# A change to a kernel

A Trainium2 kernel in raw Bass. Each change is traced through the code before it is run; then its result is given, and at the end why.

## The inputs

From the reference program:

~~~python
kernel_name = 'mk_seq_preln_d1_jaxref_r4_5ae320'
_drawn_inputs = setup_inputs
def setup_inputs(seed: int=0):
    np.random.seed(seed)
    _w = jnp.asarray
    def _L0_attn_setup():
        import jax, jax.numpy as jnp
        import numpy as np
        B, N, DIM, H, DH = (1, 512, 256, 16, 64)
        EPS = 0.001
        def _split_heads(t):
            b, n, _ = t.shape
            return t.reshape(b, n, H, DH).transpose(0, 2, 1, 3)
        key = jax.random.key(seed)
        ks = jax.random.split(key, 6)
        x = jax.random.normal(ks[0], (B, N, DIM), dtype=jnp.float32)
        scale = 1.0 / np.sqrt(DIM)
        Wq = jax.random.normal(ks[1], (DIM, H * DH), dtype=jnp.float32) * scale
        Wk = jax.random.normal(ks[2], (DIM, H * DH), dtype=jnp.float32) * scale
        Wv = jax.random.normal(ks[3], (DIM, H * DH), dtype=jnp.float32) * scale
        Wo = jax.random.normal(ks[4], (H * DH, DIM), dtype=jnp.float32) * (1.0 / np.sqrt(H * DH))
        bo = jax.random.normal(ks[5], (DIM,), dtype=jnp.float32) * 0.01
        return {'x': x, 'Wq': Wq, 'Wk': Wk, 'Wv': Wv, 'Wo': Wo, 'bo': bo}
    _L0_attn_in = _L0_attn_setup()
    def _L0_ffn_setup():
        import jax, jax.numpy as jnp
        import numpy as np
        BLOCK = 16
        _GRID = jnp.array([0.0, 0.5, 1.0, 1.5, 2.0, 3.0, 4.0, 6.0], dtype=jnp.float32)
        _MID = jnp.array([0.25, 0.75, 1.25, 1.75, 2.5, 3.5, 5.0], dtype=jnp.float32)
        def fp4_quant_dequant(x):
            shape = x.shape
            xb = x.reshape(shape[:-1] + (shape[-1] // BLOCK, BLOCK))
            scale = jnp.max(jnp.abs(xb), axis=-1, keepdims=True) / 6.0
            scale = jnp.maximum(scale, jnp.float32(1e-12))
            xn = xb / scale
            idx = jnp.searchsorted(_MID, jnp.abs(xn))
            q = _GRID[idx] * jnp.sign(xn) * scale
            return q.reshape(shape)
        def fp4_linear(x, w):
            xq = fp4_quant_dequant(x)
            wq = fp4_quant_dequant(w)
            return jnp.einsum('bsk,nk->bsn', xq, wq)
        key = jax.random.key(seed)
        k1, k2, k3, k4 = jax.random.split(key, 4)
        H, I = (256, 704)
        x = jax.random.normal(k1, (4, 1024, H), dtype=jnp.float32)
        w_gate = jax.random.normal(k2, (I, H), dtype=jnp.float32) * 0.02
        w_up = jax.random.normal(k3, (I, H), dtype=jnp.float32) * 0.02
        w_down = jax.random.normal(k4, (H, I), dtype=jnp.float32) * 0.02
        return {'x': x, 'w_gate': w_gate, 'w_up': w_up, 'w_down': w_down}
    _L0_ffn_in = _L0_ffn_setup()
    _d = {'L0_attn_x': _L0_attn_in['x'], 'L0_attn_Wq': _L0_attn_in['Wq'], 'L0_attn_Wk': _L0_attn_in['Wk'], 'L0_attn_Wv': _L0_attn_in['Wv'], 'L0_attn_Wo': _L0_attn_in['Wo'], 'L0_attn_bo': _L0_attn_in['bo'], 'L0_ffn_w_gate': _L0_ffn_in['w_gate'], 'L0_ffn_w_up': _L0_ffn_in['w_up'], 'L0_ffn_w_down': _L0_ffn_in['w_down']}
    _x0 = _d['L0_attn_x']
    _d['L0_attn_x'] = jax.random.normal(jax.random.fold_in(jax.random.key(seed), 1), (16, 512, 256), dtype=_x0.dtype)
    del _x0
    return _d
def setup_inputs(seed=0):
    import zlib
    import numpy as np
    out = dict(_drawn_inputs(seed))
    spreads = {}
    factors = {'L0_attn_bo': 5.269}
    for name, (base, spread) in spreads.items():
        noise = np.random.default_rng([zlib.crc32(name.encode()), seed]).standard_normal(out[name].shape)
        drawn = base * np.exp(spread * noise) if base else spread * noise
        out[name] = jnp.asarray(drawn.astype(out[name].dtype))
    for name, factor in factors.items():
        out[name] = (out[name] * factor).astype(out[name].dtype)
    return out
~~~

## The kernel

This version passes the check below. Parts that the changes do not touch are left out, as marked.

~~~python
from contextlib import ExitStack
import concourse.bass as bass
from concourse import mybir
ALU = mybir.AluOpType
ACT = mybir.ActivationFunctionType
AX = mybir.AxisListType
F32 = mybir.dt.float32
F32R = mybir.dt.float32r
I32 = mybir.dt.int32
BF16 = mybir.dt.bfloat16
P = 128
HALF = 2
# ... lines 13 to 19 left out
class Banks:
    def __init__(self, table):
        self.table = table
        self.last = {}
    def take(self, pe, key, seq, sem, value):
        k = self.table[key]
        if k in self.last:
            was, count, at = self.last[k]
            pe.wait_ge(was, count(at))
        self.last[k] = (sem, value, seq)
        return k
def in_turn(keys, banks):
    return {key: n % banks for n, key in enumerate(keys)}
def build_program(nc, x, Wq, Wk, Wv, Wo, bo, w_gate, w_up, w_down, out):
    SEQS, N, DIM = x.shape
    INNER = Wq.shape[1]
    FFN = w_gate.shape[0]
    DH = 64
    HEADS = INNER // DH
    PAIRS = HEADS // 2
    CHUNKS = N // P
    UNITS = CHUNKS // HALF
    ALL_CHUNKS = SEQS * CHUNKS
    ALL_HALVES = SEQS * UNITS
    KD = DIM // P
    KI = INNER // P
    KF = -(-FFN // P)
    FPAD = KF * P
    FH = FFN // 2
    VW = DH + 1
# ... lines 50 to 56 left out
    with ExitStack() as ctx:
        def sb(name, shape, dt=F32):
            return ctx.enter_context(nc.sbuf_tensor(name, shape, dt))
        def sem(name):
            return ctx.enter_context(nc.semaphore(name))
        def sems(name, n):
            return [sem(f"{name}{k}") for k in range(n)]
        wqk_hi, wqk_lo = sb("wqk_hi", [P, KD, 2 * INNER], F32R), sb("wqk_lo", [P, KD, 2 * INNER], F32R)
        wv_hi, wv_lo = sb("wv_hi", [P, KD, INNER], F32R), sb("wv_lo", [P, KD, INNER], F32R)
# ... lines 66 to 82 left out
        xT_hi, xT_lo = sb("xT_hi", [P, KD, HALF, 3 * DH], F32R), sb("xT_lo", [P, KD, HALF, 3 * DH], F32R)
        qkT = sb("qkT", [P, 2 * PAIRS, HALF * P])
# ... lines 85 to 87 left out
        state = sb("state", [P, PAIRS, VW])
# ... lines 89 to 96 left out
        xn2 = sb("xn2", [P, DIM])
        x_amax, x_scale, x_inv = sb("x_amax", [P, XB]), sb("x_scale", [P, XB]), sb("x_inv", [P, XB])
        x_scaled, x_square = sb("x_scaled", [P, DIM]), sb("x_square", [P, DIM], BF16)
        xq = sb("xq", [P, DIM])
        xqT_hi, xqT_lo = sb("xqT_hi", [P, KD, P], F32R), sb("xqT_lo", [P, KD, P], F32R)
        silu = sb("silu", [P, 2, FH])
# ... lines 103 to 107 left out
        hq = sb("hq", [P, FPAD])
        hqT_hi, hqT_lo = sb("hqT_hi", [P, KF, P], F32R), sb("hqT_lo", [P, KF, P], F32R)
# ... lines 110 to 115 stand in the diff
            sem("wv_hi_ready"), sem("attn_w_hi"), sem("attn_w_ready"), sem("wo_w_ready"))
        bias_loaded = sem("bias_loaded")
        ffn_w_loaded = sems("ffn_w_loaded", 3)
        ffn_w_step = sem("ffn_w_step")
        ffn_w_square, ffn_w_grid = sem("ffn_w_square"), sem("ffn_w_grid")
# ... lines 121 to 127 stand in the diff
        x_bias_ready = sem("x_bias_ready")
        xT_turned, xT_hi_ready, xT_ready = sem("xT_turned"), sem("xT_hi_ready"), sem("xT_ready")
        qk_projected, qk_relu, qk_ready = sem("qk_projected"), sem("qk_relu"), sem("qk_ready")
        v_projected, v_ready = sem("v_projected"), sem("v_ready")
        scores_done, probs_ready = sem("scores_done"), sem("probs_ready")
        kv_early_done, state_mid_ready = sem("kv_early_done"), sem("state_mid_ready")
        late_keys_done = sem("late_keys_done")
        k_turned, k_ready = sem("k_turned"), sem("k_ready")
        crossed_done = sem("crossed_done")
        av_done, den_ready, attn_ready = sem("av_done"), sem("den_ready"), sem("attn_ready")
        kv_done, state_ready = sem("kv_done"), sem("state_ready")
        attn_turned, attnT_hi_ready, attnT_ready = sem("attn_turned"), sem("attnT_hi_ready"), sem("attnT_ready")
        wo_done, x2_ready = sem("wo_done"), sem("x2_ready")
        ln2_stats, ln2_mean, ln2_var, ln2_rstd, ln2_shift, xn2_ready = (
            sem("ln2_stats"), sem("ln2_mean"), sem("ln2_var"), sem("ln2_rstd"), sem("ln2_shift"), sem("xn2_ready"))
        x_amax_ready, x_scale_ready, x_inv_ready, x_scaled_ready = (
            sem("x_amax_ready"), sem("x_scale_ready"), sem("x_inv_ready"), sem("x_scaled_ready"))
        x_square_ready, x_round, x_grid_ready, xq_ready = (
            sem("x_square_ready"), sem("x_round"), sem("x_grid_ready"), sem("xq_ready"))
        xq_turned, xqT_hi_ready, xqT_ready = sem("xq_turned"), sem("xqT_hi_ready"), sem("xqT_ready")
        gate_done, up_done = sem("gate_done"), sem("up_done")
        silu_ready, hid_ready = sem("silu_ready"), sem("hid_ready")
        h_amax_ready, h_scale_ready, h_inv_ready, h_scaled_ready = (
            sem("h_amax_ready"), sem("h_scale_ready"), sem("h_inv_ready"), sem("h_scaled_ready"))
        h_square_ready, h_round, h_grid_ready, hq_ready = (
            sem("h_square_ready"), sem("h_round"), sem("h_grid_ready"), sem("hq_ready"))
        hq_turned, hqT_hi_ready, hqT_ready = sem("hq_turned"), sem("hqT_hi_ready"), sem("hqT_ready")
        down_done, out_ready = sem("down_done"), sem("out_ready")
# ... lines 156 to 169 left out
        for c in range(CHUNKS):
            odd, update = c % 2 == 1, c < CHUNKS - 1
            keys += [("none", "c", c)] * (c == 2) + [("late_kv", c, n) for n in range(2) if c]
            keys += [("x", c, 0)] * (not odd) + [("scores", c, n) for n in range(2 if update else 4)]
            keys += [("k", c, n) for n in range(2) if update] + [("xq", c, 0)]
            keys += [("v", c, n) for n in range(2)] + [("kv", c, n) for n in range(2) if update]
            keys += [("av", c, n) for n in range(4)]
            for n in range(2):
                keys += [("qk", c, 2 * n), ("qk", c, 2 * n + 1)] * odd + [("hq", c, n)]
            for n in range(2):
# ... lines 180 to 185 stand in the diff
        for key in keys:
            if key[0] in ("av", "kv", "late_kv") and key[2] % 2 == 0 and len(spread) % 8 == 7:
# ... lines 188 to 190 left out
        bank_of = {**in_turn(first, 8), **in_turn(spread, 8)}
        def key_rows(pair, late):
            at = DH * ((pair >= PAIRS // 2) != late)
            return slice(at, at + DH)
        def query_rows(pair, late):
            at = DH * ((pair % 2 == 1) != late)
            return slice(at, at + DH)
        def probs_cols(pair, odd, late):
            at = 512 * odd + (2 * (pair % (PAIRS // 2)) + late) * DH
            return slice(at, at + DH)
        def early_cols(pair):
            at = pair % 2 * 3 * DH
            return slice(at, at + DH)
        def late_cols(pair):
            at = pair % 2 * 3 * DH + (1 + pair // (PAIRS // 2)) * DH
            return slice(at, at + DH)
        probs_banks = probs[:, 0:4 * 6 * DH].rearrange("p (n t) -> p n t", n=4)
        state_mid = probs[:, 1024:1024 + PAIRS * VW].rearrange("p (n e) -> p n e", e=VW)
        def key_order(pair):
            return slice(DH, 3 * DH) if pair >= PAIRS // 2 else slice(0, P)
        def key_cols(t, pair, late):
            at = t * P + DH * ((pair >= PAIRS // 2) != late)
            return slice(at, at + DH)
# ... lines 214 to 228 stand in the diff
            if which == "down":
                return [
                    ([(kt * P, kt - k0) for kt in range(k0, k1)], (wd_hi, wd_lo),
                     (slice(k0, k1), slice(j * P, (j + 1) * P)), lambda t, n=k1 - k0: t[:, 0:n, :])
                    for k0, k1 in HQ_GROUPS
                ]
            lo, hi = 2 * j * P, min((2 * j + 2) * P, FFN)
# ... lines 236 to 245 left out
        attn_weights = [
# ... lines 247 to 255 left out
        def _(sp):
# ... lines 257 to 267 left out
            def load_attn_weight(n):
                sp.dma_start(attn_weights[n][0], rows[n]).then_inc(attn_w_loaded[n], 16)
            def load_ffn_weight(n):
                which, j, _ = ffn_jobs[n]
# ... lines 272 to 282 left out
                else:
                    sp.wait_ge(cleared, 1)
# ... lines 285 to 293 left out
            sp.dma_start(bias_row[:], bo.rearrange("(a d) -> a d", a=1).broadcast_to([P, DIM])
                         ).then_inc(bias_loaded, 16)
# ... lines 296 to 308 left out
        def _(pe):
            banks = Banks(bank_of)
            def product(dst, lhs_at, rhs_at, k_tiles, first=False, last=False):
                for kt in range(k_tiles):
                    at = pe.matmul(dst, lhs_at(kt), rhs_at(kt), start=first and kt == 0,
                                   stop=last and kt == k_tiles - 1)
                return at
            def turn_x(b, c, u):
                pe.wait_ge(xn_ready, u + 1)
                k = banks.take(pe, ("x", c, 0), b, xT_ready, lambda b: 2 * (UNITS * b + c // 2 + 1) + 1 if c != "first" else 1)
                for kt in range(KD):
# ... lines 320 to 337 stand in the diff
                            ).then_inc(v_projected, 1)
            def project_qk(b, c, u, n0, n1):
                pe.wait_ge(xT_ready, 2 * u + 2)
                for n in range(n0, n1):
# ... lines 342 to 350 stand in the diff
                    last.then_inc(qk_projected, 1)
            def scores(b, c, g, u):
                t = c % 2
                pe.wait_ge(qk_ready, PAIRS * u + 4)
                to = [banks.take(pe, ("scores", c, odd), b, probs_ready,
                                 lambda b, odd=odd: 4 * (CHUNKS * b + c) + 2 * odd + 2) for odd in range(2)]
                for j in range(HALF_PAIRS):
                    if j == 2:
                        pe.wait_ge(qk_ready, PAIRS * (u + 1))
                    for late in (False, True):
                        for pair in (j, j + HALF_PAIRS):
                            at = t * P + late * DH
                            for odd in range(2):
                                rows = slice(DH * odd, DH * odd + DH)
                                cols = probs_cols(pair, 0, late)
# ... lines 366 to 369 left out
            def last_scores(b, c, g, u):
                t = c % 2
                for n in range(2):
                    pe.wait_ge(qk_ready, PAIRS * u + 4 * (n + 1))
                    to = [banks.take(pe, ("scores", c, 2 * n + odd), b, probs_ready,
                                        lambda b, m=2 * n + odd: 4 * (CHUNKS * b + c) + m + 1) for odd in range(2)]
                    for j in (2 * n, 2 * n + 1):
                        for pair in (j, j + PAIRS // 2):
                            step = 1 + pair // (PAIRS // 2)
                            cols = slice(j % 2 * 3, j % 2 * 3 + 1 + step, step)
                            for odd in range(2):
                                rows = slice(DH * odd, DH * odd + DH)
                                dst = bank[to[odd]][key_rows(pair, False), 0:6 * DH].rearrange(
# ... lines 383 to 415 left out
            def attend(b, c, g, u):
                pe.wait_ge(v_ready, 4 * (u + 1))
# ... lines 418 to 465 left out
            def last_attend(b, c, g, u):
                pe.wait_ge(v_ready, 4 * (u + 1))
# ... lines 468 to 511 left out
            def project_out(b, c, g):
                k = banks.take(pe, ("wo", c, 0), b, x2_ready, lambda b: CHUNKS * b + c + 1)
                dst = bank[k][:, 0:DIM]
# ... lines 515 to 526 left out
            def gate_up(b, c, g, half):
                cols = slice(half * FH, (half + 1) * FH)
                pe.wait_ge(xqT_hi_ready, g + 1)
                for s, (w_hi, w_lo, done, used) in enumerate(((wg_hi, wg_lo, gate_done, silu_ready),
# ... lines 531 to 533 left out
                    dst = bank[k][:, 0:FH]
# ... lines 535 to 539 left out
            def turn_hq(b, c, g, n):
# ... lines 541 to 543 left out
                for kt in range(k0, k1):
                    last = pe.transpose(turn[k][:, kt - k0, :], hq[:, kt * P:(kt + 1) * P], ident[:])
                last.then_inc(hq_turned, 1)
            def down(b, c, g):
                k = banks.take(pe, ("down", c, 0), b, out_ready, lambda b: CHUNKS * b + c - 2)
                dst = bank[k][:, 0:DIM]
                pe.wait_ge(hqT_hi_ready, 2 * (g + 1))
                product(dst, lambda kt: hqT_hi[:, kt, :], lambda kt: wd_hi[:, kt, :], KF, first=True)
                product(dst, lambda kt: hqT_hi[:, kt, :], lambda kt: wd_lo[:, kt, :], KF)
# ... lines 553 to 565 stand in the diff
                    for m, (blocks, *_) in enumerate(ffn_turns(ffn_jobs[job])):
                        m += first_turn_of(job)
                        k = banks.take(pe, W_BANKS[m], 0, ffn_w_ready, lambda b, m=m: m + 1)
                        for col, place in blocks:
                            last = pe.transpose(turn[k][:, place, :], hq[:, col:col + P], ident[:])
                        last.then_inc(ffn_w_turned, 1)
            def step(b, c):
                g, u = CHUNKS * b + c, UNITS * b + c // 2
                now, gated, downed = exists(g, ALL_CHUNKS), exists(g - 2, ALL_CHUNKS), exists(g - 3, ALL_CHUNKS)
                following = exists(u + 1, ALL_HALVES)
                project = c % 2 == 1 and now and following
# ... lines 577 to 582 stand in the diff
                        turn_hq(b, c, g - 3, n)
                if now:
                    if c:
                        late_keys(b, c)
                    if c < CHUNKS - 1:
                        scores(b, c, g, u)
# ... lines 589 to 596 left out
                if now:
                    if following:
                        project_v(b, c, u + 1, c % 2)
                    if c < CHUNKS - 1:
                        attend(b, c, g, u)
# ... lines 602 to 608 stand in the diff
                    if project:
                        project_qk(b, c, u + 1, 2 * n, 2 * n + 2)
                    if downed and (following or not gated):
                        turn_hq(b, c, g - 3, n)
                turn_weights(jobs_at(g, "project"))
                for n in range(2):
                    if gated:
                        gate_up(b, c, g - 2, n)
# ... lines 617 to 620 left out
                        turn_hq(b, c, g - 3, n)
                if project:
# ... lines 623 to 628 stand in the diff
                    project_out(b, c, g)
                turn_weights(jobs_at(g, "end"))
            run_steps(step)
        @block.scalar
        def _(act):
            def flat(t):
                return t.rearrange("p j t -> p (j t)")
            def evacuate_v(c, u, t, par, first=0):
                for n in range(2):
                    act.wait_ge(v_projected, 4 * u + 2 * t + n + 1)
                    act.activation(v1[par][:, t, n * 8:n * 8 + 8, 0:DH],
# ... lines 640 to 646 stand in the diff
            def high_x(c, u):
                act.wait_ge(xT_turned, u + 1)
                to, got = xT_hi[:].rearrange("p k h t -> p (k h) t"), turn[bank_of["x", c, 0]]
                act.activation(to[:, :, 0:P], got[:], ACT.Copy).then_inc(xT_hi_ready, 1)
                act.wait_ge(xT_hi_ready, 2 * u + 1)
                act.activation(to[:, :, P:3 * DH], to[:, :, 0:DH].bitcast(F32), ACT.Copy).then_inc(xT_hi_ready, 1)
            def high_weight(n):
                src, hi, _ = attn_weights[n]
                act.wait_ge(attn_w_loaded[n], 16)
                act.activation(hi, src, ACT.Copy).then_inc(attn_w_hi, 1)
            def high_ffn_weights(jobs):
                for job in jobs:
                    for m, (_, (hi, _), (rows, cols), part) in enumerate(ffn_turns(ffn_jobs[job])):
                        m += first_turn_of(job)
                        act.wait_ge(ffn_w_turned, m + 1)
                        act.activation(hi[:, rows, cols], part(turn[bank_of[W_BANKS[m]]]),
                                       ACT.Copy).then_inc(ffn_w_hi, 1)
            def normalize_x(u, par):
                act.wait_ge(ln1_shift, u + 1)
                for t in range(HALF):
# ... lines 667 to 669 left out
            def square_weights(job):
                act.wait_ge(ffn_w_step, 4 * job + 4)
# ... lines 672 to 694 stand in the diff
                    act.wait_ge(xq_turned, g - 1)
                    act.activation(flat(xqT_hi[:]), flat(turn[bank_of["xq", c, 0]][:, 0:KD, :]),
                                   ACT.Copy).then_inc(xqT_hi_ready, 1)
                def silu_of(half):
                    act.wait_ge(gate_done, 2 * (g - 2) + half + 1)
                    act.wait_ge(hid_ready, 2 * (g - 3) + half + 1)
                    act.activation(silu[:, half, :], bank[bank_of["gate_up", c, 2 * half]][:, 0:FH],
                                   ACT.Silu).then_inc(silu_ready, 1)
# ... lines 703 to 734 left out
            def step(b, c):
                g, u = CHUNKS * b + c, UNITS * b + c // 2
                now, normed = exists(g, ALL_CHUNKS), exists(g - 1, ALL_CHUNKS)
                gated, downed = exists(g - 2, ALL_CHUNKS), exists(g - 3, ALL_CHUNKS)
                following = exists(u + 1, ALL_HALVES)
                project = c % 2 == 1 and now and following
# ... lines 741 to 748 left out
                def high_hq(n):
                    k0, k1 = HQ_GROUPS[n]
                    act.wait_ge(hq_turned, 2 * (g - 3) + n + 1)
                    act.activation(flat(hqT_hi[:, k0:k1, :]), flat(turn[bank_of["hq", c, n]][:, 0:k1 - k0, :]),
                                   ACT.Copy).then_inc(hqT_hi_ready, 1)
                def high_xq():
                    act.wait_ge(xq_turned, g - 1)
                    act.activation(flat(xqT_hi[:]), flat(turn[bank_of["xq", c, 0]][:, 0:KD, :]),
# ... lines 757 to 762 stand in the diff
                        high_hq(n)
                if now and c < CHUNKS - 1:
                    for n in range(2):
                        act.wait_ge(k_turned, 2 * ((CHUNKS - 1) * b + c) + n + 1)
                        act.activation(k_tok[:, n * 512:(n + 1) * 512], flat(turn[bank_of["k", c, n]][:]),
# ... lines 768 to 774 stand in the diff
                    act.wait_ge(ln2_shift, g)
                    act.activation(xn2[:], x2[:, (c - 1) % CHUNKS, :], ACT.Identity, bias=shift2[:],
# ... lines 777 to 779 left out
                if normed:
# ... lines 781 to 798 stand in the diff
                for half in range(2):
                    if gated:
# ... lines 801 to 803 left out
                        act.activation(silu[:, half, :], bank[bank_of["gate_up", c, 2 * half]][:, 0:FH],
# ... lines 805 to 815 stand in the diff
                                   ).then_inc(h_square_ready, 1)
                if c % 2 == 1 and now and exists(u + 2, ALL_HALVES):
                    normalize_x(u + 2, c // 2)
                high_ffn_weights(jobs_at(g, "end"))
            run_steps(step)
        @block.gpsimd
        def _(pool):
# ... lines 823 to 852 left out
            def add_bias(u, par):
                pool.wait_ge(x_loaded[par], 16 * (u // 2 + 1))
                if u >= 2:
                    pool.wait_ge(x2_ready, 2 * u - 2)
                pool.tensor_tensor(x_bias[par][:], x_in[par][:],
                                   bias_row[:].rearrange("p (a d) -> p a d", a=1).broadcast_to([P, HALF, DIM]),
                                   ALU.add).then_inc(x_bias_ready, 1)
# ... lines 860 to 867 left out
            def scale_weights(jobs):
                for job in jobs:
                    cols = ffn_jobs[job][2]
                    nb = cols // FP4_BLOCK
                    pool.wait_ge(ffn_w_grid, 2 * job + 2)
                    if job:
                        pool.wait_ge(ffn_w_turned, first_turn_of(job))
# ... lines 875 to 917 stand in the diff
                    if g == 1:
                        scale_weights((5,))
# ... lines 920 to 923 left out
                if project:
# ... lines 925 to 934 left out
        def _(dve):
# ... lines 936 to 941 left out
            def low(dst, src, hi, sem, value, done):
                dve.wait_ge(sem, value)
                dve.tensor_tensor(dst, src, hi.bitcast(F32), ALU.subtract).then_inc(done, 1)
# ... lines 945 to 958 left out
            def low_x(c, u):
                hi, lo = (t[:].rearrange("p k h t -> p (k h) t") for t in (xT_hi, xT_lo))
                got = turn[bank_of["x", c, 0]]
                low(lo[:, :, 0:P], got[:], hi[:, :, 0:P], xT_hi_ready, 2 * u + 1, xT_ready)
                dve.wait_ge(xT_ready, 2 * u + 1)
                dve.tensor_copy(lo[:, :, P:3 * DH], lo[:, :, 0:DH].bitcast(F32)).then_inc(xT_ready, 1)
            def round_begin(amax, scale, inv, src, sem, value, amax_ready, scale_ready, inv_ready, g):
                dve.wait_ge(sem, value)
# ... lines 967 to 972 left out
            def round_scale(scaled, src, inv, n, inv_ready, scaled_ready, g):
                dve.wait_ge(inv_ready, g + 1)
                dve.scalar_tensor_tensor(blocks(scaled), blocks(src), -TIE_DOWN, each(inv, n, FP4_BLOCK), ALU.mult,
                                         ALU.mult).then_inc(scaled_ready, 1)
            def round_end(scaled, square, square_ready, chain, done, g):
                dve.wait_ge(square_ready, g + 1)
                dve.scalar_tensor_tensor(scaled, square, SQUARE_SHIFT, scaled, ALU.add, ALU.add).then_inc(chain, 1)
# ... lines 980 to 987 stand in the diff
            last.then_inc(cleared, 1)
# ... lines 989 to 991 left out
            for n in (0, 1):
# ... lines 993 to 1000 stand in the diff
                src, hi, lo = attn_weights[n]
                low(lo, src, hi, attn_w_hi, n - 1, attn_w_ready)
            def quantize_begin(job):
                cols = ffn_jobs[job][2]
                nb = cols // FP4_BLOCK
                tile = w_stage[job % 3][:, 0:cols]
                amax, scale, inv = h_amax[:, 0:nb], w_scales[job % 4][:, 0:nb], h_inv[:, 0:nb]
                at = 4 * job
                dve.wait_ge(ffn_w_loaded[job % 3], sum(
                    32 if ffn_jobs[n][0] != "down" and (2 * ffn_jobs[n][1] + 2) * P > FFN else 16
                    for n in range(job % 3, job + 1, 3)))
                dve.tensor_reduce(amax, blocks(tile), AX.X, ALU.max, apply_absolute_value=True
                                  ).then_inc(ffn_w_step, 1)
                dve.wait_ge(ffn_w_step, at + 1)
                if job >= 4:
                    dve.wait_ge(ffn_w_quantized, job - 3)
                dve.tensor_scalar(scale, amax, -1 / 6, -SCALE_FLOOR, ALU.mult, ALU.min).then_inc(ffn_w_step, 1)
                dve.wait_ge(ffn_w_step, at + 2)
                dve.reciprocal(inv, scale).then_inc(ffn_w_step, 1)
                dve.wait_ge(ffn_w_step, at + 3)
                dve.scalar_tensor_tensor(blocks(tile), blocks(tile), -TIE_DOWN, each(inv, nb, FP4_BLOCK), ALU.mult,
                                         ALU.mult).then_inc(ffn_w_step, 1)
            def quantize_end(job):
                cols = ffn_jobs[job][2]
                tile, square = w_stage[job % 3][:, 0:cols], w_square[:, job % 2, 0:cols]
                dve.wait_ge(ffn_w_square, job + 1)
                dve.scalar_tensor_tensor(tile, square, SQUARE_SHIFT, tile, ALU.add, ALU.add).then_inc(ffn_w_grid, 1)
                dve.wait_ge(ffn_w_grid, 2 * job + 1)
                dve.scalar_tensor_tensor(tile, square, SQUARE_SHIFT, tile, ALU.add, ALU.subtract
                                         ).then_inc(ffn_w_grid, 1)
            def low_ffn_weights(jobs):
                for job in jobs:
                    for m, (_, (hi, lo), (rows, cols), part) in enumerate(ffn_turns(ffn_jobs[job])):
                        m += first_turn_of(job)
                        low(lo[:, rows, cols], part(turn[bank_of[W_BANKS[m]]]), hi[:, rows, cols],
                            ffn_w_hi, m + 1, ffn_w_ready)
# ... lines 1037 to 1051 stand in the diff
                gated, downed = exists(g - 2, ALL_CHUNKS), exists(g - 3, ALL_CHUNKS)
                par = c // 2
                def is_step(n):
                    return g == n
# ... lines 1056 to 1112 left out
                def begin_x():
                    round_begin(x_amax[:], x_scale[:], x_inv[:], xn2[:], xn2_ready, g, x_amax_ready,
                                x_scale_ready, x_inv_ready, g - 1)
                    round_scale(x_scaled[:], xn2[:], x_inv[:], XB, x_inv_ready, x_scaled_ready, g - 1)
# ... lines 1117 to 1134 left out
                if not now:
# ... lines 1136 to 1160 left out
                            low_hq(n)
                        residual()
# ... lines 1163 to 1168 stand in the diff
                        low_hq(n)
                if now and c:
                    add_late()
                if normed:
# ... lines 1173 to 1175 left out
                if normed:
                    variance()
# ... lines 1178 to 1199 stand in the diff
                    round_h(g - 3)
                if now:
                    normalize(0)
# ... lines 1203 to 1217 stand in the diff
                        gated_by_silu(half)
# ... lines 1219 to 1227 stand in the diff
                    ln1_begin(u + 2, par)
                    dve.wait_ge(ln1_stats, u + 3)
# ... lines 1230 to 1235 left out
                if now:
                    dve.wait_ge(wo_done, g + 1)
                    dve.wait_ge(x_bias_ready, u + 1)
                    dve.tensor_tensor(x2[:, c, :], bank[bank_of["wo", c, 0]][:, 0:DIM], x_bias[par][:, c % 2, :],
# ... lines 1240 to 1247 stand in the diff
        "L0_ffn_w_gate", "L0_ffn_w_up", "L0_ffn_w_down"]
def kernel(**inputs):
# ... lines 1250 to 1263 left out
~~~

## The check

Each version is built for the chip and then run in the instruction-level simulator with its race detector on. The run must end, and the outputs must be finite and agree with the reference within bounds. A version can fail by a data race, a semaphore race, a deadlock, NaN or inf, wrong values, a read of memory that it has not written, or a refusal by the build. The simulator fills memory that was never written with NaN and refuses most reads of bytes that still belong to an earlier tile. The race detector takes semaphore waits and drains, with what follows from them, as order. Queue order serves between TensorE's matmuls and transposes, except in the row-tile case below; on another engine it does not order a compute instruction's write after an earlier compute instruction's read, whatever the distance. It also counts as data races, when nothing orders them, two engines on one PSUM bank and 32-partition quadrant, reads included; two matmuls from different row tiles of one tiling mode into one bank and quadrant; and two Pool instructions in which different Q7 cores both read or both write the same 16 partitions, the cores being counted from each operand's start partition. A wait on an engine's compute instruction covers its earlier compute instructions. Most reads of SBUF or PSUM bytes last written under another tensor's name are refused, padding included.

## Change 1, to the kernel above

~~~diff
--- before.py
+++ after.py
@@ -110,6 +110,7 @@
         out_sb = sb("out_sb", [P, 2, DIM])
         banks_all = ctx.enter_context(nc.psum_tensor("bank", [P, 8, 512], F32))
         bank = [banks_all[:, k, :] for k in range(8)]
+        state_flat = state[:].rearrange("p n e -> p (n e)")
         turn = [t.rearrange("p (j t) -> p j t", t=P) for t in bank]
         attn_w_loaded = sems("attn_w_loaded", 6)
         wv_hi_ready, attn_w_hi, attn_w_ready, wo_w_ready = (
@@ -121,7 +122,7 @@
         ffn_w_quantized = sem("ffn_w_quantized")
         ffn_w_turned, ffn_w_hi, ffn_w_ready = sem("ffn_w_turned"), sem("ffn_w_hi"), sem("ffn_w_ready")
         zeroed, masked, constants_ready = sem("zeroed"), sem("masked"), sem("constants_ready")
-        cleared = sem("cleared")
+        cleared, state_cleared = sem("cleared"), sem("state_cleared")
         x_loaded = sems("x_loaded", 2)
         ln1_stats, ln1_mean, ln1_var, ln1_rstd, ln1_shift, xn_ready = (
             sem("ln1_stats"), sem("ln1_mean"), sem("ln1_var"), sem("ln1_rstd"), sem("ln1_shift"), sem("xn_ready"))
@@ -180,6 +181,9 @@
                 keys += [("gate_up", c, 2 * n), ("gate_up", c, 2 * n + 1), ("attn", c, n)]
             keys += [("qk", c, n) for n in range(4, PAIRS) if odd] + [("down", c, 0), ("wo", c, 0)]
         QK_ORDER = [0, 4, 2, 6, 1, 5, 3, 7]
+        FIRST_QK_ORDER = [0, 2, 4, 6, 1, 3, 5, 7]
+        def qk_tile(u, n):
+            return (QK_ORDER if u else FIRST_QK_ORDER)[n]
         first = [("x", "first", 0)] + [("v", "first", n) for n in range(2 * HALF)]
         first += [("qk", "first", n) for n in range(PAIRS)]
         spread = []
@@ -214,15 +218,15 @@
         ffn_jobs = [(which, j, 2 * DIM) for which in ("gate", "up") for j in range(KF // 2)]
         GATE_UP_JOBS = len(ffn_jobs)
         ffn_jobs += [("down", r, FFN) for r in range(KD)]
-        JOBS_AT = {(0, "attend"): (0,), (0, "update"): (1,), (0, "end"): (2,), (1, "scores"): (3,),
-                   (1, "project"): (4,), (1, "end"): (5,), (2, "update"): (6,), (2, "end"): (7,)}
+        JOBS_AT = {(0, "begin"): (0,), (0, "attend"): (1,), (0, "out"): (2,), (1, "scores"): (3,),
+                   (1, "project"): (4,), (1, "out"): (5,), (2, "attend"): (6,), (2, "end"): (7,)}
         def jobs_at(g, place):
             return JOBS_AT.get((g, place), ())
         def first_turn_of(job):
             return job if job < GATE_UP_JOBS else GATE_UP_JOBS + (job - GATE_UP_JOBS) * len(HQ_GROUPS)
         w_scales = [h_scale[:], w_scale[:, 0, :], w_scale[:, 1, :], w_scale[:, 2, :]]
         w_stage = [hid[:], silu[:].rearrange("p h f -> p (h f)"), h_scaled[:]]
-        W_BANKS = [("hq", 0, 0), ("hq", 0, 1), ("gate_up", 0, 2), ("xq", 1, 0), ("gate_up", 1, 0), ("gate_up", 1, 2),
+        W_BANKS = [("xq", 0, 0), ("gate_up", 0, 0), ("gate_up", 0, 1), ("xq", 1, 0), ("hq", 1, 0), ("hq", 1, 0),
                    ("hq", 2, 0), ("hq", 2, 1), ("hq", 2, 0), ("hq", 2, 1)]
         def ffn_turns(job):
             which, j, _ = job
@@ -320,18 +324,37 @@
                     for t in range(HALF):
                         last = pe.transpose(turn[k][:, kt * HALF + t, :], xn[:, t, kt * P:(kt + 1) * P], ident[:])
                 last.then_inc(xT_turned, 1)
-            def project_v(b, c, u, t, first=0):
+            def project_first_v():
+                pe.wait_ge(wv_hi_ready, 2)
+                dst = {}
+                for n in range(2):
+                    pe.wait_ge(xT_hi_ready, n + 1)
+                    cols, at = slice(n * 512, (n + 1) * 512), key_order(n * PAIRS // 2)
+                    for t in range(HALF):
+                        k = banks.take(pe, ("v", "first", 2 * t + n), 0, v_ready, lambda b, t=t, n=n: 2 * t + n + 1)
+                        dst[t, n] = bank[k][:]
+                        product(dst[t, n], lambda kt: xT_hi[:, kt, t, at], lambda kt: wv_hi[:, kt, cols], KD,
+                                first=True)
+                pe.wait_ge(attn_w_ready, 2)
+                for n in range(2):
+                    cols, at = slice(n * 512, (n + 1) * 512), key_order(n * PAIRS // 2)
+                    for t in range(HALF):
+                        product(dst[t, n], lambda kt: xT_hi[:, kt, t, at], lambda kt: wv_lo[:, kt, cols], KD)
+                for t in range(HALF):
+                    for n in range(2):
+                        pe.wait_ge(xT_ready, n + 1)
+                        cols, at = slice(n * 512, (n + 1) * 512), key_order(n * PAIRS // 2)
+                        product(dst[t, n], lambda kt: xT_lo[:, kt, t, at], lambda kt: wv_hi[:, kt, cols], KD, last=True
+                                ).then_inc(v_projected, 1)
+            def project_v(b, c, u, t):
                 for n in range(2):
                     pe.wait_ge(xT_hi_ready, 2 * u + n + 1)
                     cols = slice(n * 512, (n + 1) * 512)
-                    k = banks.take(pe, ("v", c, first + n), b, v_ready,
-                                   lambda b, n=n: 4 * (UNITS * b + c // 2 + 1) + 2 * t + n + 1 if c != "first"
-                                   else 2 * t + n + 1)
+                    k = banks.take(pe, ("v", c, n), b, v_ready,
+                                   lambda b, n=n: 4 * (UNITS * b + c // 2 + 1) + 2 * t + n + 1)
                     dst = bank[k][:]
                     at = key_order(n * PAIRS // 2)
                     product(dst, lambda kt: xT_hi[:, kt, t, at], lambda kt: wv_hi[:, kt, cols], KD, first=True)
-                    if c == "first" and not t:
-                        pe.wait_ge(attn_w_ready, 2)
                     product(dst, lambda kt: xT_hi[:, kt, t, at], lambda kt: wv_lo[:, kt, cols], KD)
                     pe.wait_ge(xT_ready, 2 * u + n + 1)
                     product(dst, lambda kt: xT_lo[:, kt, t, at], lambda kt: wv_hi[:, kt, cols], KD, last=True
@@ -342,9 +365,10 @@
                     k = banks.take(pe, ("qk", c, n), b, qk_relu,
                                    lambda b, n=n: PAIRS * (UNITS * b + c // 2 + 1) + n + 1 if c != "first" else n + 1)
                     for s in range(2):
-                        at = slice((2 * QK_ORDER[n] + s) * P, (2 * QK_ORDER[n] + s + 1) * P)
+                        m = 2 * qk_tile(u, n) + s
+                        at = slice(m * P, (m + 1) * P)
                         dst = bank[k][:, s * HALF * P:(s + 1) * HALF * P]
-                        to = key_order(max(2 * QK_ORDER[n] + s - PAIRS, 0))
+                        to = key_order(max(m - PAIRS, 0))
                         product(dst, lambda kt: wqk_hi[:, kt, at], lambda kt: xT_hi[:, kt, :, to], KD, first=True)
                         product(dst, lambda kt: wqk_lo[:, kt, at], lambda kt: xT_hi[:, kt, :, to], KD)
                         last = product(dst, lambda kt: wqk_hi[:, kt, at], lambda kt: xT_lo[:, kt, :, to], KD, last=True)
@@ -553,13 +577,20 @@
                 pe.wait_ge(hqT_ready, 2 * (g + 1))
                 product(dst, lambda kt: hqT_lo[:, kt, :], lambda kt: wd_hi[:, kt, :], KF, last=True
                         ).then_inc(down_done, 1)
+            def idle_products(n, cols):
+                for _ in range(n):
+                    pe.matmul(bank[bank_of["qk", "first", 2]][:, 0:cols], state_flat[:, 0:P], state_flat[:, 0:cols],
+                              start=True, stop=True)
+            pe.wait_ge(state_cleared, 1)
+            idle_products(3, 512)
             pe.wait_ge(constants_ready, 6)
             turn_x(0, "first", 0)
-            pe.wait_ge(wv_hi_ready, 2)
-            for t in range(HALF):
-                project_v(0, "first", 0, t, 2 * t)
+            idle_products(2, 256)
+            project_first_v()
+            pe.wait_ge(attn_w_ready, 3)
+            project_qk(0, "first", 0, 0, 2)
             pe.wait_ge(attn_w_ready, 4)
-            project_qk(0, "first", 0, 0, PAIRS)
+            project_qk(0, "first", 0, 2, PAIRS)
             def turn_weights(jobs):
                 for job in jobs:
                     pe.wait_ge(ffn_w_quantized, job + 1)
@@ -577,6 +608,7 @@
                 last = now and not following
                 if c % 2 == 0 and following:
                     turn_x(b, c, u + 1)
+                turn_weights(jobs_at(g, "begin"))
                 if last:
                     turn_xq(b, c, g - 2)
                     for n in range(2):
@@ -602,7 +634,6 @@
                     else:
                         last_attend(b, c, g, u)
                 turn_weights(jobs_at(g, "attend"))
-                turn_weights(jobs_at(g, "update"))
                 if g in (2, 3):
                     pe.wait_ge(ffn_w_ready, first_turn_of(GATE_UP_JOBS if g == 2 else len(ffn_jobs)))
                 for n in range(2):
@@ -623,6 +654,7 @@
                     project_qk(b, c, u + 1, 4, PAIRS)
                 if downed and not last:
                     down(b, c, g - 3)
+                turn_weights(jobs_at(g, "out"))
                 if now:
                     if g == 0:
                         pe.wait_ge(wo_w_ready, 2)
@@ -640,7 +672,7 @@
                                    bank[bank_of["v", c, first + n]][:].rearrange("p (h e) -> p h e", e=DH),
                                    ACT.Copy).then_inc(v_ready, 1)
             def relu_qk(c, u, n):
-                m = QK_ORDER[n]
+                m = qk_tile(u, n)
                 act.wait_ge(qk_projected, PAIRS * u + n + 1)
                 act.activation(flat(qkT[:, 2 * m:2 * m + 2, :]), bank[bank_of["qk", c, n]][:], ACT.Relu
                                ).then_inc(qk_relu, 1)
@@ -672,23 +704,26 @@
                 cols = ffn_jobs[job][2]
                 act.activation(w_square[:, job % 2, 0:cols], w_stage[job % 3][:, 0:cols], ACT.Square,
                                scale=SQUARE_SCALE).then_inc(ffn_w_square, 1)
+            act.wait_ge(state_cleared, 1)
+            act.activation(silu[0:1, 0, 0:1], state_flat[0:1, 0:1], ACT.Silu)
             normalize_x(0, 0)
             high_x("first", 0)
-            for n in range(2, 6):
+            for n in range(2, 4):
                 high_weight(n)
             for t in range(HALF):
                 evacuate_v("first", 0, t, 0, 2 * t)
+            for n in range(2):
+                relu_qk("first", 0, n)
+                high_weight(4 + n)
             normalize_x(1, 1)
-            for n in range(3):
+            for n in range(2, 4):
                 relu_qk("first", 0, n)
             square_weights(0)
-            for n in range(3, 5):
+            for n in range(4, 6):
                 relu_qk("first", 0, n)
             square_weights(1)
-            for n in range(5, 7):
+            for n in range(6, PAIRS):
                 relu_qk("first", 0, n)
-            square_weights(2)
-            relu_qk("first", 0, 7)
             def tail(b, c):
                 g = CHUNKS * b + c
                 def high_xq():
@@ -757,6 +792,7 @@
                                    ACT.Copy).then_inc(xqT_hi_ready, 1)
                 if c % 2 == 0 and following:
                     high_x(c, u + 1)
+                high_ffn_weights(jobs_at(g, "begin"))
                 if last:
                     high_xq()
                     for n in range(2):
@@ -768,7 +804,7 @@
                                        ACT.Copy).then_inc(k_ready, 1)
                 high_ffn_weights(jobs_at(g, "scores"))
                 if g == 0:
-                    square_weights(3)
+                    square_weights(2)
                 if gated and not last:
                     high_xq()
                 if normed:
@@ -781,18 +817,17 @@
                     act.wait_ge(x_scaled_ready, g)
                     act.activation(x_square[:], x_scaled[:], ACT.Square, scale=SQUARE_SCALE
                                    ).then_inc(x_square_ready, 1)
+                if g == 1:
+                    square_weights(4)
                 high_ffn_weights(jobs_at(g, "attend"))
-                high_ffn_weights(jobs_at(g, "update"))
-                if g == 1:
-                    square_weights(5)
                 for n in range(2):
                     if project:
                         relu_qk(c, u + 1, 2 * n)
                         relu_qk(c, u + 1, 2 * n + 1)
                     if downed and not last:
                         high_hq(n)
-                    if g == 1 and n == 1:
-                        square_weights(6)
+                    if g == 1 and n == 0:
+                        square_weights(5)
                 high_ffn_weights(jobs_at(g, "project"))
                 if g == 2:
                     act.wait_ge(ffn_w_quantized, len(ffn_jobs))
@@ -805,11 +840,16 @@
                                        ACT.Silu).then_inc(silu_ready, 1)
                     if now:
                         high_attn(half)
+                if g == 0:
+                    square_weights(3)
                 if project:
                     for n in range(4, PAIRS):
                         relu_qk(c, u + 1, n)
-                if g < 2:
-                    square_weights(4 if g == 0 else 7)
+                        if g == 1 and n == 5:
+                            square_weights(6)
+                high_ffn_weights(jobs_at(g, "out"))
+                if g == 1:
+                    square_weights(7)
                 if gated:
                     act.wait_ge(h_scaled_ready, g - 1)
                     act.activation(h_square[:], h_scaled[:], ACT.Square, scale=SQUARE_SCALE
@@ -875,43 +915,45 @@
                     pool.tensor_tensor(blocks(hq[:, 0:cols], nb), blocks(w_stage[job % 3][:, 0:cols], nb),
                                        each(w_scales[job % 4][:, 0:nb], nb), ALU.mult).then_inc(ffn_w_quantized, 1)
             def add_eps(u, n):
-                at = qkT[:, 2 * QK_ORDER[n]:2 * QK_ORDER[n] + 2, :].rearrange("p j t -> p (j t)")
+                m = qk_tile(u, n)
+                at = qkT[:, 2 * m:2 * m + 2, :].rearrange("p j t -> p (j t)")
                 pool.wait_ge(qk_relu, PAIRS * u + n + 1)
                 pool.tensor_scalar(at, at, QK_EPS, 1.0, ALU.add, ALU.mult).then_inc(qk_ready, 1)
             rstd_1(0)
             rstd_1(1)
-            for n in range(5):
+            for n in range(6):
                 add_eps(0, n)
             scale_weights((0,))
-            for n in range(5, PAIRS):
+            for n in range(6, PAIRS):
                 add_eps(0, n)
-            pool.wait_ge(bias_loaded, 16)
-            add_bias(0, 0)
             def step(b, c):
                 g, u = CHUNKS * b + c, UNITS * b + c // 2
                 project = c % 2 == 1 and exists(g, ALL_CHUNKS) and exists(u + 1, ALL_HALVES)
                 if g == 0:
-                    scale_weights((1, 2))
+                    scale_weights((1,))
+                    pool.wait_ge(bias_loaded, 16)
+                    add_bias(0, 0)
+                    scale_weights((2,))
                 if exists(g - 1, ALL_CHUNKS):
                     pool.wait_ge(ln2_var, g)
                     pool.tensor_tensor(rstd2[:], var2[:], minus_half[:, 0:1], ALU.pow).then_inc(ln2_rstd, 1)
                     pool.wait_ge(ln2_rstd, g)
                     pool.tensor_tensor(shift2[:], minus_mean2[:], rstd2[:], ALU.mult).then_inc(ln2_shift, 1)
-                    if g == 1:
-                        scale_weights((4,))
                     pool.wait_ge(x_grid_ready, g)
                     if g >= 2:
                         pool.wait_ge(xq_turned, g - 1)
                     pool.tensor_tensor(blocks(xq[:], XB), blocks(x_scaled[:], XB), each(x_scale[:], XB),
                                        ALU.mult).then_inc(xq_ready, 1)
-                    if g == 2:
-                        scale_weights((7,))
                 if c % 2 == 0 and exists(u + 1, ALL_HALVES):
                     add_bias(u + 1, 1 - c // 2)
                 if c % 2 == 1 and exists(g - 3, ALL_CHUNKS) and g < ALL_CHUNKS - 2:
                     scale_h(g - 3)
                 if g == 0:
                     scale_weights((3,))
+                if g == 1:
+                    scale_weights((4,))
+                if g == 2:
+                    scale_weights((7,))
                 if project:
                     for n in range(4):
                         add_eps(u + 1, n)
@@ -980,8 +1022,8 @@
                 dve.wait_ge(chain, g + 1)
                 dve.scalar_tensor_tensor(scaled, square, SQUARE_SHIFT, scaled, ALU.add, ALU.subtract
                                          ).then_inc(done, 1)
+            dve.memset(state[:], 0.0).then_inc(state_cleared, 1)
             dve.memset(hq[:, FFN:FPAD], 0.0)
-            dve.memset(state[:], 0.0)
             for k in range(2):
                 last = dve.memset(v1[k][:, :, :, DH:VW], 1.0)
             last = dve.memset(w_stage[2][:, DIM:2 * DIM], 0.0)
@@ -993,8 +1035,6 @@
                 src, hi, lo = attn_weights[n]
                 dve.wait_ge(attn_w_loaded[n], 16)
                 dve.tensor_copy(hi, src).then_inc(wv_hi_ready, 1)
-            for n in (0, 1):
-                src, hi, lo = attn_weights[n]
                 low(lo, src, hi, wv_hi_ready, n + 1, attn_w_ready)
             low_x("first", 0)
             for n in (2, 3):
@@ -1037,15 +1077,14 @@
             ln1_begin(1, 1)
             dve.wait_ge(ln1_stats, 2)
             ln1_var_of(1)
-            for n in (4, 5):
-                src, hi, lo = attn_weights[n]
-                low(lo, src, hi, attn_w_hi, n - 1, wo_w_ready)
             quantize_begin(0)
             quantize_begin(1)
             quantize_end(0)
             quantize_begin(2)
             quantize_end(1)
-            quantize_end(2)
+            def low_wo(n):
+                src, hi, lo = attn_weights[4 + n]
+                low(lo, src, hi, attn_w_hi, n + 3, wo_w_ready)
             def step(b, c):
                 g, u = CHUNKS * b + c, UNITS * b + c // 2
                 now, normed = exists(g, ALL_CHUNKS), exists(g - 1, ALL_CHUNKS)
@@ -1163,6 +1202,7 @@
                     return
                 if c % 2 == 0 and following:
                     low_x(c, u + 1)
+                low_ffn_weights(jobs_at(g, "begin"))
                 if last:
                     low_xq()
                     for n in range(2):
@@ -1178,22 +1218,25 @@
                 if now:
                     for n in range(1, 2 if c < CHUNKS - 1 else 4):
                         mask(n)
+                low_ffn_weights(jobs_at(g, "scores"))
                 if is_step(0):
-                    quantize_begin(3)
+                    quantize_end(2)
                 if is_step(1):
-                    quantize_end(4)
-                    quantize_begin(5)
+                    quantize_begin(4)
                 if gated and not last:
                     low_xq()
-                if normed:
+                if is_step(2):
+                    quantize_end(7)
+                elif normed:
                     begin_x()
-                if is_step(1):
-                    quantize_end(5)
-                low_ffn_weights(jobs_at(g, "scores"))
                 if last:
                     residual()
                 if now and c < CHUNKS - 1:
                     add_early()
+                if is_step(1):
+                    quantize_end(4)
+                if is_step(2):
+                    begin_x()
                 if normed:
                     end_x()
                 if downed and c % 2 == 1 and not last:
@@ -1203,15 +1246,14 @@
                     normalize(1)
                 low_ffn_weights(jobs_at(g, "attend"))
                 if is_step(0):
-                    quantize_end(3)
+                    for n in range(2):
+                        low_wo(n)
                 if is_step(1):
-                    quantize_begin(6)
-                low_ffn_weights(jobs_at(g, "update"))
+                    quantize_begin(5)
+                    quantize_end(5)
                 if downed and not last:
                     for n in range(2):
                         low_hq(n)
-                if is_step(1):
-                    quantize_end(6)
                 low_ffn_weights(jobs_at(g, "project"))
                 for half in range(2):
                     if gated:
@@ -1219,9 +1261,11 @@
                     if now:
                         low_attn(half)
                 if is_step(0):
-                    quantize_begin(4)
+                    quantize_begin(3)
                 if is_step(1):
-                    quantize_begin(7)
+                    quantize_begin(6)
+                    quantize_end(6)
+                low_ffn_weights(jobs_at(g, "out"))
                 if gated:
                     begin_h()
                 if norm:
@@ -1240,8 +1284,10 @@
                                       ALU.add).then_inc(x2_ready, 1)
                     dve.wait_ge(x2_ready, g + 1)
                     dve.bn_stats(stats2[:], x2[:, c, :]).then_inc(ln2_stats, 1)
+                if is_step(0):
+                    quantize_end(3)
                 if is_step(1):
-                    quantize_end(7)
+                    quantize_begin(7)
                 low_ffn_weights(jobs_at(g, "end"))
             run_steps(step)
 _INS = ["L0_attn_x", "L0_attn_Wq", "L0_attn_Wk", "L0_attn_Wv", "L0_attn_Wo", "L0_attn_bo",
~~~

### Trace

1. The hunks in order.
- `state_flat`: a view of `state` as [P, 520].
- New semaphore `state_cleared`.
- `FIRST_QK_ORDER` and `qk_tile(u, n)`: tile order for u = 0.
- `JOBS_AT` and `W_BANKS`: weight turns move to new places and banks.
- `project_first_v`: four open groups. `project_v` loses `first`.
- `project_qk`: index through `qk_tile`.
- PE prologue: `idle_products`, then a split on `attn_w_ready` 3 and 4.
- PE step: "begin" and "out" turns.
- ACT prologue: a Silu on `silu[0:1, 0, 0:1]`, with `high_weight(4)` and `(5)` among the relus.
- ACT step: `square_weights` 2 to 7 move.
- Pool: `add_bias(0, 0)` and `scale_weights` move.
- DVE: `state` memset first, `low_wo`, and `quantize_*` moves.

2. `idle_products` operands. DVE writes all 520 columns of `state` and increments `state_cleared`; PE waits for 1. The products read columns 0:128 and 0:512, both written and both F32. The destination is `bank_of["qk","first",2]`. `first` lists x = 0, v = 1 to 4, qk 0 = 5, qk 1 = 6, qk 2 = 7, so bank 7. x uses bank 0 and v uses 1 to 4. Real qk 2 enters bank 7 on the same engine with `start`, and nobody reads bank 7 before `qk_projected`. Both use all 128 rows, so no different row tiles appear. Closed.

3. `project_first_v`. Four groups are open at once in banks 1, 2, 3, 4. The Trainium skill says a `first_mm` clears bits only in its own bank, so partial sums survive. Closing order is (0,0), (0,1), (1,0), (1,1), giving `v_projected` 1 to 4. ACT waits for `4u + 2t + n + 1` and reads bank `("v","first",2t+n)`, which matches. `attn_w_ready` 2 precedes `wv_lo`; DVE now increments it after each copy, still 1 then 2. `xT_ready` n+1 precedes `xT_lo`. Closed.

4. qk order. With u = 0, n = 0, 1 give m = 0, 1, 4, 5, all below PAIRS = 8, the query columns, after `attn_w_ready` 3. n = 2 gives m = 8, 9 after 4. That weight 2 holds the query columns lies in left-out lines. The first four tiles are {0, 2, 4, 6} in both orders, so `scores` waiting for `qk_ready` 4 gets the same set. `project_qk`, `relu_qk` and `add_eps` all use `qk_tile(u, n)`.

5. `low_wo`: n = 0, 1 wait for `attn_w_hi` 3, 4. ACT's `high_weight` order is 2, 3, 4, 5, so the counts are 3 and 4. PE waits for `wo_w_ready` 2 in step 0 after the "out" turns; DVE issues `low_wo` after "attend". No cycle. Where the wo sources are staged is not printed, so the longer lifetime cannot be checked.

6. Order of the weight pipeline. DVE begins 0, 1, 2 in the prologue, 3 in step 0, and 4, 5, 6, 7 in step 1; it ends 0, 1 in the prologue, 2, 3 in step 0, 4, 5, 6 in step 1, and 7 in step 2. ACT squares go 0 to 7 in order, so `ffn_w_step` 4·job + 4 and `ffn_w_grid` 2·job + 2 count correctly. `w_square[job % 2]`: square 2 waits for step 12, after end 0; square 3 for 16, after end 1; square 4 for 20, after end 2; square 7 for 32, after end 5. Each wait covers the earlier read.

7. Could step 0 deadlock? PE's begin turn needs `ffn_w_quantized` 1: Pool job 0 after `add_eps` 5, ACT relu 5 before it, `ffn_w_grid` 2 from end 0. Pool job 1 needs `ffn_w_turned` 1, PE's begin turn. End 2 needs square 2, issued by ACT after the k copies. Pool job 2 needs `ffn_w_turned` 2, the "attend" turn, which needs job 1. "out" needs job 2; `project_out` follows, then x2, then end 3, which frees Pool job 3. `add_bias(0, 0)` stands before job 2, so x2 has it. No cycle.

8. Steps 1 and 2. End 4 needs square 4, behind `x_scaled_ready` 1; `begin_x` precedes end 4. End 5 needs square 5, which ACT issues at n == 0, after `begin 5` is free to run. PE turn 5 takes the bank of turn 4 after `ffn_w_ready` 5, given by DVE at "project". End 6 needs square 6 at relu n = 5, whose products precede turn 5. Square 7 needs begin 7, behind x2, needing only earlier ACT work as printed. In step 2, end 7 then `add_early` then `begin_x`; ACT waits for `x_scaled_ready` 2 and nothing printed makes `add_early` need later ACT work.

9. The ACT warm-up: `act.activation(silu[0:1, 0, 0:1], state_flat[0:1, 0:1], ACT.Silu)`. The source is cleared. The target is `silu`, and `w_stage[1]` is `silu[:]` flattened. Job 1 is gate j = 1, 512 columns, so its DMA writes partition 0, column 0, the same four bytes. What orders that DMA after the ACT write? The only printed SP wait in that loader is `sp.wait_ge(cleared, 1)`. `cleared` is incremented by a DVE memset, and DVE has waited for nothing from ACT by then. ACT waits for `state_cleared`, the first DVE memset, after which nothing printed makes SP's load of job 1 wait for ACT. The reuse gates on `ffn_w_quantized` can apply only from job 3 on, for job 1 is the first use of the slot.

10. Does another chain close it? Before the change no printed instruction wrote `silu` ahead of job 1's load, so no such wait was needed. The diff adds none on SP. Attention loads have six separate semaphores, giving no printed reason for SP to wait on ACT first. The rest of the SP stream is left out and could hold such a wait, but none printed does. Later readers of `silu` wait for the DMA, not for the ACT write, which does not order the two writes.

11. Forecast. Counts, banks and the moved quantization stages hold up on the printed lines. The unclosed place is the one-element Silu into `silu` against the DMA of job 1: two writes to the same bytes from two queues with no order shown. A data race is the likely failure, with doubt left by the unprinted SP lines.

Verdict before the run: it fails with a data race (chance of passing: 42 in 100).

### Result

The version failed with a data race.

~~~text
RaceCondition: Single-core race (core 0)
WRITE(silu) without proper synchronization with prior op WRITE(silu) which is Activation instruction #1, but this WRITE is only synchronized with Activation instructions through #0. The current op is SDMA packets on HWDGE queue of SP (qSPDynamicHW) engines 0,1,2,3,4,5,6,7,8,9,10,11,12,13,14,15 (#10 on engine 0).
Prior Instruction I-21064 : ACT Activation wait:S[state_cleared]>=1 out=[dt.float32@silu_set:[[704, 1], [1, 1]]] in=[dt.float32@state_set:[[520, 1], [1, 1]], 0, 1, 0] func=ActivationFunctionType.Silu 
Current Instruction I-62 :  SP DMACopy out=[dt.float32@silu_set:[[704, 128], [256, 2], [1, 256]]] in=[dt.float32@in_L0_ffn_w_gate_set+65536:[[256, 128], [32768, 2], [1, 256]]] queue=qSPDynamicHW mode=Copy oob_is_err=True cce_op=AluOpType.bypass single_packet=False ant_dge_precooked=True  update:S[ffn_w_loaded1]+=16
~~~

## Trying a fix

Steps 9 and 10 found it: Activation instruction #1, the one-element Silu behind `state_cleared`, writes `silu`, and SP's gate DMA, counted on `ffn_w_loaded1`, is synchronized only through Activation #0. The warm-up needs a target whose next writer already waits for ACT; `x_square` has that, without a new semaphore.

~~~diff
--- before.py
+++ after.py
@@ -706,5 +706,5 @@
                                scale=SQUARE_SCALE).then_inc(ffn_w_square, 1)
             act.wait_ge(state_cleared, 1)
-            act.activation(silu[0:1, 0, 0:1], state_flat[0:1, 0:1], ACT.Silu)
+            act.activation(x_square[0:1, 0:1], state_flat[0:1, 0:1], ACT.Silu)
             normalize_x(0, 0)
             high_x("first", 0)
~~~

No DMA in the printed lines writes `x_square`. Its first full write waits for `x_scaled_ready` 1, which follows `xn2_ready` from a later ACT instruction, so the warm-up is covered; the DVE reader then waits for `x_square_ready`. No count or allocation changes. The doubt is a second fault behind this one, such as the longer life of the `wo` sources until `low_wo`, or a moved quantization stage. A pass is somewhat more likely than not. Chance of passing: 70 in 100.

The patched version failed with a data race.

~~~text
RaceCondition: Single-core race (core 0)
READ(attn) without proper synchronization with prior op WRITE(attn) which is DVE instruction #53, but this READ is only synchronized with DVE instructions through #52.
Prior Instruction I-25157 : DVE TensorTensor wait:S[den_ready]>=2 out=[dt.float32@attn_set+512:[[1024, 128], [64, 2], [128, 4], [1, 64]]] in=[dt.float32@bank_set+2048:[[4096, 128], [512, 2], [65, 4], [1, 64]], dt.float32@inv_den_set+8:[[16, 128], [1, 8], [0, 64]]] op=AluOpType.mult  update:S[attn_ready]++1
Current Instruction I-25161 : DVE TensorTensor wait:S[attn_w_hi]>=3 out=[dt.float32r@wo_lo_set:[[2048, 128], [1, 1024]]] in=[dt.float32@attn_set:[[1024, 128], [1, 1024]], dt.float32@wo_hi_set:[[2048, 128], [1, 1024]]] op=AluOpType.subtract  update:S[wo_w_ready]++1
~~~

### A second try, on top of the first

The run no longer reports the warm-up's write, so the first fault is gone and one that it hid now shows. DVE's `low_wo(0)`, waiting for `attn_w_hi` 3, reads its source from `attn`, all 1024 columns. DVE #53, waiting for `den_ready` 2 and incrementing `attn_ready`, has just written attention results into `attn`. The change moved both wo subtractions from the prologue to the place after "attend" in step 0, so `wo_lo` would get attention values minus `wo_hi`; a wait would only order the wrong read. The subtractions must precede every reuse of their staging tensors. Before `quantize_begin(0)` they also precede `ffn_w_step` 4, which ACT awaits in `square_weights(0)`; that orders ACT's later writes behind the second source, whose tensor is not printed.

~~~diff
--- before.py
+++ after.py
@@ -1078,4 +1078,7 @@
             dve.wait_ge(ln1_stats, 2)
             ln1_var_of(1)
+            for n in (4, 5):
+                src, hi, lo = attn_weights[n]
+                low(lo, src, hi, attn_w_hi, n - 1, wo_w_ready)
             quantize_begin(0)
             quantize_begin(1)
@@ -1083,7 +1086,4 @@
             quantize_begin(2)
             quantize_end(1)
-            def low_wo(n):
-                src, hi, lo = attn_weights[4 + n]
-                low(lo, src, hi, attn_w_hi, n + 3, wo_w_ready)
             def step(b, c):
                 g, u = CHUNKS * b + c, UNITS * b + c // 2
@@ -1246,7 +1246,4 @@
                     normalize(1)
                 low_ffn_weights(jobs_at(g, "attend"))
-                if is_step(0):
-                    for n in range(2):
-                        low_wo(n)
                 if is_step(1):
                     quantize_begin(5)
~~~

Both wo sources are read before step 0 writes `attn`, and later DVE waits on `ffn_w_step` cover those reads. `attn_w_hi` 3 and 4 come from ACT after relu 0 and 1, which need `attn_w_ready` 3 and the first v products, all fed by earlier DVE work, so no cycle arises. `wo_w_ready` still reaches 2. The remaining risk is another hidden fault in the moved quantization or weight-turn banks, whose left-out users cannot be checked. Chance of passing: 71 in 100.

The patched version passed the check.

The run confirms that both reported races are gone; the patched version was not run on a chip. The patch cures them, but it gives up the later place of both wo subtractions. The second message shows only `attn` reused; the `ffn_w_step` argument for the second source is a guess at left-out lines. Restoring `low_wo(0)` ahead of the `attn` writes is the part that the message supports.

## Why change 1 failed

Two writes to the same bytes from two queues need an order that follows from waits, directly or through a chain over other engines; the first message reports that none covers the Silu. Before the change no printed instruction wrote `silu` ahead of job 1's load, so no such order was needed.

The second fault has another rule: a staging buffer has to be read to the end before its next contents are written. A wait placed after that write makes the read ordered and still wrong. Before the change both wo subtractions stood in the DVE prologue, ahead of step 0 and its attention results.

On a chip the Trainium skill says engines are independent and unsynchronized concurrent access is a real hazard. Were the Silu late, one weight of job 1 would be overwritten and then quantized. That needs an unlikely timing, and was not run.

The trace in hindsight. The forecast before the change's run was right. Step 9 decided it, and the result settles the doubt in step 10 about the unprinted SP lines: no wait there covers the Silu. Step 5 found no cycle, which holds, and left open where the wo sources are staged. That open point held the second fault: the run of the first try shows one source in `attn`. Step 11 was wrong to name the Silu as the one unclosed place; it dropped the point that step 5 had left open. Step 4 rested on left-out lines for what weight 2 holds. The patched version's pass agrees with its reading.

To carry over. When a warm-up or dummy instruction is given a buffer as its throwaway output, check every alias of that buffer, and check that the next access to the same bytes, by a DMA, another engine or, off TensorE, the same engine, is ordered after the instruction by a wait or an explicit drain, or by a chain that follows from them. When a read of staged data is moved later, find the staging buffer's next writer first.
